# A change to a kernel

A Trainium2 kernel in raw Bass. Each change is traced through the code before it is run; then its result is given, and at the end why.

## The inputs

The reference program's inputs, by name, type and shape:

~~~text
x: float32 [8, 256, 128]
ctx_1024: float32 [8, 256, 128]
g_xattn: float32 [2]
g_ffn: float32 [2]
L0_xattn_Wq: float32 [128, 128]
L0_xattn_bq: float32 [128]
L0_xattn_Wk: float32 [128, 128]
L0_xattn_bk: float32 [128]
L0_xattn_Wv: float32 [128, 128]
L0_xattn_bv: float32 [128]
L0_xattn_Wo: float32 [128, 128]
L0_xattn_bo: float32 [128]
L0_ffn_integration_weight: float32 [128]
L0_ffn_mu: float32 [128]
L0_ffn_router_w1: float32 [128, 32]
L0_ffn_router_b1: float32 [32]
L0_ffn_router_w2: float32 [32, 8]
L0_ffn_router_b2: float32 [8]
L0_ffn_halt_w1: float32 [128, 32]
L0_ffn_halt_b1: float32 [32]
L0_ffn_halt_w2: float32 [32, 1]
L0_ffn_halt_b2: float32 [1]
L0_ffn_expert_w1: float32 [8, 256, 64]
L0_ffn_expert_b1: float32 [8, 64]
L0_ffn_expert_w2: float32 [8, 64, 384]
L0_ffn_expert_b2: float32 [8, 384]
L0_ffn_shared_w1: float32 [256, 64]
L0_ffn_shared_b1: float32 [64]
L0_ffn_shared_w2: float32 [64, 384]
L0_ffn_shared_b2: float32 [384]
L0_ffn_shared_weight: float32 []
L0_ffn_refine_w1: float32 [128, 256]
L0_ffn_refine_b1: float32 [256]
L0_ffn_refine_w2: float32 [256, 128]
L0_ffn_refine_b2: float32 [128]
L1_ffn_Wr: float32 [128, 8]
L1_ffn_br: float32 [8]
L1_ffn_W1: float32 [8, 128, 512]
L1_ffn_b1: float32 [8, 512]
L1_ffn_W2: float32 [8, 128, 512]
L1_ffn_b2: float32 [8, 512]
L1_ffn_W3: float32 [8, 512, 128]
L1_ffn_b3: float32 [8, 128]
~~~

## The kernel

This version passes the check below. Parts that the changes do not touch are left out, as marked.

~~~python
from contextlib import ExitStack
import concourse.bass as bass
from concourse import mybir
F32 = mybir.dt.float32
F32R = mybir.dt.float32r
BF16 = mybir.dt.bfloat16
U32 = mybir.dt.uint32
U16 = mybir.dt.uint16
F8 = mybir.dt.float8e4
ALU = mybir.AluOpType
ACT = mybir.ActivationFunctionType
AX = mybir.AxisListType
B, S, D = 8, 256, 128
T = B * S
P = 128
NT = T // P
CH = 512
NC = T // CH
TC = CH // P
BC = CH // S
H, HD = 16, 8
PAIRS = H // 2
GROUPS = H // 4
ROWS = 6 * HD
EPS = 1e-5
E = 8
HID = 64
DT = 0.1
FF = 512
MT = FF // P
ONE_BF16 = 0x3F80
CAP = 40.0
class Chain:
    def __init__(self, engine, semaphore):
        self.engine, self.semaphore, self.n = engine, semaphore, 0
    def then(self, instruction):
        instruction.then_inc(self.semaphore, 1)
        self.n += 1
    def wait(self):
        self.engine.wait_ge(self.semaphore, self.n)
def flamingo(nc, a, out):
    ctx = ExitStack()
    with ctx:
        def sb(name, shape, dt=F32):
            return ctx.enter_context(nc.sbuf_tensor(name, shape, dt))
        def sem(name):
            return ctx.enter_context(nc.semaphore(name))
# ... lines 48 to 53 left out
        meanvar = sb("meanvar", [P, NT, 2])
        rstd = sb("rstd", [P, NT])
        minus_half = sb("minus_half", [P, NT])
# ... lines 57 to 65 left out
        eb2 = sb("eb2", [P, 3 * D])
        choice_rows = sb("choice_rows", [P, 6])
        eb2_rest = sb("eb2_rest", [P, 3 * D])
        eb2_parts = sb("eb2_parts", [P, 2, 3 * D], BF16)
        eb2_rows = sb("eb2_rows", [P, 2, 3 * D], BF16)
# ... lines 71 to 81 left out
        fw2 = sb("fw2", [P, 2, D])
        iw = sb("iw", [P, D])
        fb2 = sb("fb2", [P, D])
        stage_a = ctx.enter_context(ExitStack())
        def sa(name, shape, dt=F32):
            return stage_a.enter_context(nc.sbuf_tensor(name, shape, dt))
# ... lines 88 to 110 left out
        def parts_view(memory):
            return memory[:, 0:3 * CH].bitcast(BF16).rearrange("p (s r n) -> p s r n", s=2, r=3)
# ... lines 113 to 116 left out
        def sm(name, shape, dt=F32):
            return stage_b.enter_context(nc.sbuf_tensor(name, shape, dt))
# ... lines 119 to 146 left out
        def sc(name, shape, dt=F32):
            return stage_c.enter_context(nc.sbuf_tensor(name, shape, dt))
# ... lines 149 to 178 left out
        stacked = nc.dram_tensor("stacked", [2, D, 6, T], BF16).ap()
        bank = [ctx.enter_context(nc.psum_tensor(f"bank{i}", [P, CH], F32)) for i in range(8)]
# ... lines 181 to 187 left out
        stats_ready = sem("stats_ready")
        rstd_ready = sem("rstd_ready")
# ... lines 190 to 193 left out
        xT_psum = sem("xT_psum")
# ... lines 195 to 213 left out
        y_psum = sem("y_psum")
        x1_ready = sem("x1_ready")
        dve_step = sem("dve_step")
        pool_step = sem("pool_step")
        out_done = sem("out_done")
        weights_in = sem("weights_in")
        route_zero = sem("route_zero")
        eb2_ready = sem("eb2_ready")
        selectors_in = sem("selectors_in")
        router_psum = sem("router_psum")
# ... lines 224 to 276 left out
        added = sem("added")
        fb2_ready = sem("fb2_ready")
        N_CONSTS = 9
        N_WEIGHTS = 23
        block = ctx.enter_context(nc.Block())
        def chunk(c):
            return slice(c * CH, (c + 1) * CH)
        def gate_use(it, c):
            return (4 + 3 * it) * c + 4 * NC * it
        @block.sync
        def _(sp):
# ... lines 288 to 292 left out
            for c in range(1, NC):
                sp.dma_start(x[:, c * TC:(c + 1) * TC, :], xv[:, c * TC:(c + 1) * TC, :]).then_inc(x_in[c], 16)
            for dst, src in ((rw1, "rw1"), (rw2, "rw2"), (rb1, "rb1"), (ew1, "ew1"), (eb1, "eb1"), (ew2, "ew2"), (eb2, "eb2"),
                             (choice_rows, "choice_rows"), (sw1, "sw1"), (sb1, "sb1"), (sw2, "sw2"), (sb2, "sb2"), (hw2, "hw2"),
                             (mu, "mu"), (iota24, "iota24"), (fw1, "fw1"), (fb1, "fb1"), (fw2, "fw2")):
                sp.dma_start(dst[:], a[src]).then_inc(weights_in, 16)
            for dst, src in ((rb2, "rb2"), (hb2, "hb2"), (iw, "iw"), (fb2, "fb2")):
                sp.dma_start(dst[:], a[src].partition_broadcast(P)).then_inc(weights_in, 16)
            sp.dma_start(shared_w[:, 0:1], a["shared_w"].partition_broadcast(P)).then_inc(weights_in, 16)
            for c in range(NC):
                sp.wait_ge(parts_ready, c + 1)
                pc = parts_of[c]
                for s, r0, r1, lo in ((0, 0, 3, 0), (0, 3, 4, 2), (0, 4, 6, 1)):
                    sp.dma_start(stacked[s, :, r0:r1, chunk(c)], pc[:, s, lo:lo + r1 - r0, :]).then_inc(stacked_out[c], 16)
                for r0, r1, part in ((0, 3, 2), (3, 5, 1), (5, 6, 0)):
                    sp.dma_start(stacked[1, :, r0:r1, chunk(c)],
                                 pc[:, 1, part:part + 1, :].to_broadcast([P, r1 - r0, CH])).then_inc(stacked_out[c], 16)
                sp.wait_ge(stacked_out[c], 96)
                sp.wait_ge(ks_zero, c + 1)
                for h in range(2):
                    rows = slice(ROWS * h, ROWS * h + ROWS)
                    view = stacked.rearrange("s (p a d) r n -> s a (d r) p n", a=2, d=HD)
                    sp.dma_start(qs[rows, :, chunk(c)], view[0, h, :, :, chunk(c)]).then_inc(stacks_in[c], 16)
                    sp.dma_start(ks[rows, :, h, chunk(c)], view[1, h, :, :, chunk(c)]).then_inc(stacks_in[c], 16)
                    sp.dma_start(ks[96:102, :, h, chunk(c)].bitcast(U16), a["max_rows"][h].rearrange("r (p n) -> r p n", p=PAIRS)).then_inc(stacks_in[c], 16)
            sp.wait_ge(x1_ready, B)
            sp.dma_start(choice_sel.bitcast(U16), a["choice_sel"]).then_inc(selectors_in, 16)
            sp.dma_start(weight_sel, a["weight_sel"]).then_inc(selectors_in, 16)
            sp.wait_ge(gate_psum, gate_use(1, NC))
            sp.dma_start(ctxT2[:], a["ctxT"]).then_inc(ctx2_in, 16)
            cv = a["ctx"].rearrange("(t p) f -> p t f", p=P)
            for c in range(NC):
                sp.dma_start(ctxm[:, c * TC:(c + 1) * TC, :], cv[:, c * TC:(c + 1) * TC, :]).then_inc(ctx2_in, 16)
            for dst, src in ((wr, a["wr"]), (br, a["br"].partition_broadcast(P)), (b12, a["b12"]), (b3, a["b3"]), (iota8, a["iota8"])):
                sp.dma_start(dst[:], src).then_inc(small2_in, 16)
            for e in range(E):
                if e >= 2:
                    sp.wait_ge(down_psum, NC * (e - 1))
                    sp.wait_ge(w12_ready, e - 1)
                sp.dma_start(w12[:, e % 2, 0, :], a["w1"][e]).then_inc(w_in[e], 16)
                sp.dma_start(w12[:, e % 2, 1, :], a["w2"][e]).then_inc(w_in[e], 16)
                sp.dma_start(w3[:, e % 2, :, :], a["w3"][e]).then_inc(w_in[e], 16)
            ov = out.rearrange("(t p) f -> p t f", p=P)
            for c in range(NC):
                sp.wait_ge(added, NC * (E - 1) + c + 1)
                sp.dma_start(ov[:, c * TC:(c + 1) * TC, :], x[:, c * TC:(c + 1) * TC, :]).then_inc(out_done, 16)
            sp.wait_ge(out_done, 16 * NC)
        @block.gpsimd
        def _(pool):
            steps = Chain(pool, pool_step)
            nc.gpsimd.memset(minus_half[:], -0.5)
            steps.then(nc.gpsimd.memset(v_aug[:], 1.0))
            for c in range(NC):
                nc.gpsimd.memset(ks[:, :, :, chunk(c)].bitcast(F32), 0.0).then_inc(ks_zero, 1)
            def rstd_of(norm):
                for c in range(NC):
                    pool.wait_ge(stats_ready, NC * norm + c + 1)
                    r = rstd[:, c * TC:(c + 1) * TC]
                    steps.then(nc.gpsimd.tensor_scalar(r, meanvar[:, c * TC:(c + 1) * TC, 1], EPS, None, ALU.add))
                    steps.wait()
                    nc.gpsimd.tensor_tensor(r, r, minus_half[:, 0:TC], ALU.pow).then_inc(rstd_ready, 1)
            rstd_of(0)
            pool.wait_ge(bo_gated, 1)
            for c in range(NC):
                pool.wait_ge(xn_ready, c + 1)
                xc = x[:, c * TC:(c + 1) * TC, :]
                nc.gpsimd.tensor_tensor(xc, xc, bo[:].rearrange("p (o f) -> p o f", o=1).to_broadcast([P, TC, D]), ALU.add).then_inc(xb_ready, 1)
            for b in range(B):
                if b % BC == 0:
                    pool.wait_ge(v_ready, b // BC + 1)
                if b >= BC:
                    pool.wait_ge(pv_done, GROUPS * (b - BC + 1))
                nc.gpsimd.tensor_copy(v_aug[:, b % BC, :, :, 0:HD], v_all[:, 2 * b:2 * b + 2, :, :]).then_inc(v_aug_ready, 1)
            pool.wait_ge(weights_in, 16 * N_WEIGHTS)
            for i in range(3):
                part = eb2_parts[:, 0, :]
                steps.then(nc.gpsimd.tensor_copy(part, eb2[:]))
                steps.wait()
                for k in range(2):
                    rows = choice_rows[:, 3 * k + i:3 * k + i + 1]
                    if i == 0:
                        steps.then(nc.gpsimd.tensor_scalar(eb2_rows[:, k, :], part, rows, None, ALU.mult))
                    else:
                        steps.then(nc.gpsimd.tensor_scalar(eb2_parts[:, 1, :], part, rows, None, ALU.mult))
                        steps.wait()
                        steps.then(nc.gpsimd.tensor_tensor(eb2_rows[:, k, :], eb2_rows[:, k, :], eb2_parts[:, 1, :], ALU.add))
                    steps.wait()
                if i < 2:
                    steps.then(nc.gpsimd.tensor_tensor(eb2[:], eb2[:], part, ALU.subtract))
                    steps.wait()
            pool.sem_inc(eb2_ready, 1)
            for i in range(2):
                nc.gpsimd.tensor_tensor(fw2[:, i, :], fw2[:, i, :], iw[:], ALU.mult)
            nc.gpsimd.tensor_tensor(fb2[:], fb2[:], iw[:], ALU.mult).then_inc(fb2_ready, 1)
            rstd_of(1)
            pool.wait_ge(x1_ready, B)
            nc.gpsimd.memset(route, 0.0).then_inc(route_zero, 1)
            for c in range(NC):
                pool.wait_ge(xn_ready, NC + c + 1)
                pool.wait_ge(xT_psum, NC + c + 1)
                pool.wait_ge(fb2_ready, 1)
                xc = xn[:, c * TC:(c + 1) * TC, :]
                steps.then(nc.gpsimd.tensor_tensor(xc, xc, fb2[:].rearrange("p (o f) -> p o f", o=1).to_broadcast([P, TC, D]), ALU.add))
            pool.wait_ge(chosen_ready, 16)
            for it in range(2):
                for c in range(NC):
                    n = it * NC + c
                    for j in range(4):
                        e = 4 * n + j
                        pool.wait_ge(gelu_done, 5 * n + j + 1)
                        nc.gpsimd.tensor_tensor(hidden[:, 1, j, c, :], unmasked[:, e % 2, :], chosen[:, 1, j, c, :], ALU.mult).then_inc(masked_second, 1)
            rstd_of(2)
            def split_weights(e):
                pool.wait_ge(w_in[e], 48)
                if e >= 2:
                    pool.wait_ge(up_psum, NC * MT * (e - 1))
                steps.then(nc.gpsimd.tensor_copy(w12_hi[:, e % 2, :, :], w12[:, e % 2, :, :]))
                steps.wait()
                nc.gpsimd.tensor_tensor(w12_lo[:, e % 2, :, :], w12[:, e % 2, :, :], w12_hi[:, e % 2, :, :].bitcast(F32),
                                        ALU.subtract).then_inc(w12_ready, 1)
            pool.wait_ge(x2_ready, NC)
            split_weights(0)
            rstd_of(3)
            for c in range(NC):
                pool.wait_ge(xT_ready, 3 * NC + c + 1)
                pool.wait_ge(xT_hi_ready, c + 1)
                nc.gpsimd.tensor_tensor(xT_lo[:, chunk(c)], xT[:, chunk(c)], xT_hi[:, chunk(c)].bitcast(F32), ALU.subtract).then_inc(xT_lo_ready, 1)
            for e in range(1, E):
                split_weights(e)
        @block.scalar
        def _(act):
# ... lines 424 to 428 left out
            for c in range(NC):
                act.wait_ge(xT_psum, c + 1)
                nc.scalar.copy(xT[:, chunk(c)], bank[4 * (c % 2)][:]).then_inc(xT_ready, 1)
                act.wait_ge(qkv_psum, c + 1)
# ... lines 433 to 440 left out
            for b in range(B):
                for h in range(H):
# ... lines 443 to 447 left out
                    act.wait_ge(s2_ready, H * b + h + 1)
                    if h == 4 and b == 0:
                        act.wait_ge(stacked_out[2], 96)
                    if h % 4 == 0 and g >= 2:
                        act.wait_ge(pv_done, g - 1)
                    nc.scalar.activation(probs[:, g % 2, h % 4, :, :], s2[h % 2][:].rearrange("p (k q) -> p k q", k=2), ACT.Exp,
                                         scale=float(HD) ** -0.5).then_inc(exp_done, 1)
            act.wait_ge(weights_in, 16 * N_WEIGHTS)
            for c in range(NC):
                act.wait_ge(xT_psum, NC + c + 1)
                nc.scalar.copy(xT[:, chunk(c)], bank[c][:]).then_inc(xT_ready, 1)
                act.wait_ge(router_psum, c + 1)
# ... lines 460 to 474 left out
            def gelus(it, c):
                n = NC * it + c
                for j in range(4):
                    e = 4 * n + j
                    act.wait_ge(hidden_psum, 5 * n + j + 1)
                    if e >= 2:
                        act.wait_ge(masked_first, e - 1)
                        act.wait_ge(masked_second, e - 1)
                    nc.scalar.activation(unmasked[:, e % 2, :], bank[(5 * n + j) % 2][:], ACT.Gelu, bias=eb1[:, j:j + 1]).then_inc(gelu_done, 1)
                act.wait_ge(hidden_psum, 5 * n + 5)
                nc.scalar.activation(shared_h[:, c, :], bank[(5 * n + 4) % 2][0:96, :], ACT.Gelu, bias=sb1[:, 0:1]).then_inc(gelu_done, 1)
            def softplus(it, c):
                for k in range(3):
                    u = 3 * (NC * it + c) + k
                    act.wait_ge(capped_ready, u + 1)
                    t = soft[:, k, c % 2, :]
                    steps.then(nc.scalar.activation(t, t, ACT.Exp))
                    steps.wait()
                    nc.scalar.activation(t, t, ACT.Ln, bias=1.0).then_inc(ln_done, 1)
            def sigmoids(it, c):
                n = NC * it + c
                if n:
                    act.wait_ge(state_ready, n)
                outs = [(halt, hb2[:, 0:1])] + [(sig_g[:, k, :], sb2[:, 2:3] if k == 0 else 0.0) for k in range(3)]
                if it:
                    outs += [(sig_a[:, k, :], sb2[:, 0:1] if k == 0 else 0.0) for k in range(3)]
                for i, (dst, bias) in enumerate(outs):
                    w = gate_use(it, c) + i
                    act.wait_ge(gate_psum, w + 1)
                    nc.scalar.activation(dst[:] if i == 0 else dst, bank[5 + w % 3][:], ACT.Sigmoid, bias=bias).then_inc(sigmoid_done, 1)
            for it in range(2):
                for c in range(NC):
# ... lines 507 to 513 left out
            for c in range(NC):
                for m in range(2):
                    act.wait_ge(refine_psum, 2 * c + m + 1)
                    if c >= 1 and m == 0:
                        act.wait_ge(refined_psum, c)
                    nc.scalar.activation(w2t[:, m, :], bank[m][:], ACT.Gelu, bias=fb1[:, m:m + 1]).then_inc(refine_h_ready, 1)
            for c in range(NC):
                act.wait_ge(xT_psum, 2 * NC + c + 1)
                nc.scalar.copy(xT[:, chunk(c)], bank[4 + c][:]).then_inc(xT_ready, 1)
            for b in range(B + 1):
# ... lines 524 to 536 left out
            for c in range(NC):
                act.wait_ge(xT_psum, 3 * NC + c + 1)
                nc.scalar.copy(xT[:, chunk(c)], bank[c][:]).then_inc(xT_ready, 1)
            for c in range(NC):
# ... lines 541 to 553 left out
        def _(dve):
            steps = Chain(dve, dve_step)
            def layer_norm_stats(c):
                for t in range(c * TC, (c + 1) * TC):
                    steps.then(nc.vector.bn_stats(stats[:, t, :], x[:, t, :]))
                steps.wait()
                for t in range(c * TC, (c + 1) * TC):
                    last = nc.vector.bn_aggr(meanvar[:, t, :], stats[:, t, :])
                last.then_inc(stats_ready, 1)
            def layer_norm_apply(c, n):
                dve.wait_ge(rstd_ready, n)
                for t in range(c * TC, (c + 1) * TC):
                    last = nc.vector.tensor_scalar(xn[:, t, :], x[:, t, :], meanvar[:, t, 0:1], rstd[:, t:t + 1],
                                                   ALU.subtract, ALU.mult)
                last.then_inc(xn_ready, 1)
            for c in range(NC):
                dve.wait_ge(x_in[c], 16)
                layer_norm_stats(c)
            dve.wait_ge(consts_in, 16 * N_CONSTS)
            steps.then(nc.vector.tensor_copy(identb[:], ident[:]))
            dve.wait_ge(tg_ready, 1)
            nc.vector.tensor_scalar(bo[:], bo[:], tg[:, 0:1], None, ALU.mult).then_inc(bo_gated, 1)
            for c in range(NC):
                layer_norm_apply(c, c + 1)
            for c in range(NC):
                dve.wait_ge(qkv_psum, c + 1)
                vb = bank[4 * (c % 2) + 3][:].rearrange("p (t f) -> p t f", f=D)
                nc.vector.tensor_tensor(v_all[:, c * TC:(c + 1) * TC].rearrange("p t h d -> p t (h d)"), vb,
                                        bv[:].rearrange("p (o f) -> p o f", o=1).to_broadcast([P, TC, D]), ALU.add).then_inc(v_ready, 1)
                for s in range(2):
                    pc = parts_of[c][:, s]
                    dve.wait_ge(qk_high, 4 * c + 2 * s + 2)
                    nc.vector.tensor_tensor(rest[:, s, :], qk[:, s, :], pc[:, 2, :], ALU.subtract).then_inc(qk_used, 1)
                    dve.wait_ge(qk_used, 2 * c + s + 1)
                    steps.then(nc.vector.tensor_copy(pc[:, 1, :], rest[:, s, :]))
                    steps.wait()
                    last = nc.vector.tensor_tensor(pc[:, 0, :], rest[:, s, :], pc[:, 1, :], ALU.subtract)
                    if s == 0:
                        steps.then(last)
                last.then_inc(parts_ready, 1)
            def maxima(b, p):
                n = PAIRS * b + p
                dve.wait_ge(s1_ready, n + 1)
                i, j = s1[n % 2]
                for h, bk in enumerate((i, j)):
                    last = nc.vector.tensor_reduce(negmax[:, p, h, :], bank[bk][:].rearrange("p (q k) -> p q k", q=2), AX.X, ALU.max, negate=True)
                last.then_inc(max_done, 1)
            def split_maxima(b):
                dve.wait_ge(max_done, PAIRS * (b + 1))
                if b:
                    dve.wait_ge(maxT_psum, 2 * b)
                hi, mid, lo = (max_parts[:, :, :, :, i].rearrange("p q r h -> p r h q") for i in range(3))
                steps.then(nc.vector.tensor_copy(hi, negmax[:]))
                steps.wait()
                steps.then(nc.vector.tensor_tensor(max_rest[:], negmax[:], hi, ALU.subtract))
                steps.wait()
                steps.then(nc.vector.tensor_copy(mid, max_rest[:]))
                steps.wait()
                nc.vector.tensor_tensor(lo, max_rest[:], mid, ALU.subtract).then_inc(max_parts_ready, 1)
            def normalise(b, half):
                n = 2 * b + half
                dve.wait_ge(pv_done, GROUPS * b + 2 * half + 2)
                if b >= 2 and half == 0:
                    dve.wait_ge(y_psum, b - 1)
                if n == 0:
                    dve.wait_ge(stacked_out[1], 96)
                if n:
                    dve.wait_ge(attn_ready, n)
                steps.then(nc.vector.transpose(sumsT[:].rearrange("p i r -> p (i r)"), o[half][:]))
                steps.wait()
                steps.then(nc.vector.reciprocal(recip[:], sumsT[:, :, HD]))
                steps.wait()
                steps.then(nc.vector.transpose(recips[:].rearrange("p a q -> p (a q)"), recip[:].rearrange("p (i o) -> p i o", o=1).to_broadcast([P, CH // 32, 32])))
                steps.wait()
                nc.vector.tensor_tensor(attnT[:, b % BC, 2 * half:2 * half + 2, :], o[half][:].rearrange("p (a q) -> p a q", a=2),
                                        recips[:], ALU.mult).then_inc(attn_ready, 1)
            def residual(b):
                dve.wait_ge(y_psum, b + 1)
                if b % BC == 0:
                    dve.wait_ge(xb_ready, b // BC + 1)
                xb = x[:, 2 * b:2 * b + 2, :].rearrange("p t f -> p (t f)")
                nc.vector.scalar_tensor_tensor(xb, s2[0][:, 0:2 * D], tg[:, 0:1], xb, ALU.mult, ALU.add).then_inc(x1_ready, 1)
            for p in range(PAIRS):
                maxima(0, p)
            split_maxima(0)
            for b in range(B):
                for p in range(PAIRS):
                    if p == 3 and b > 0:
                        residual(b - 1)
                    if p == 5 and b > 0 and b % BC == 0:
                        dve.wait_ge(x1_ready, b)
                        layer_norm_stats(b // BC - 1)
                    if b + 1 < B:
                        maxima(b + 1, p)
                if b + 1 < B:
                    split_maxima(b + 1)
                normalise(b, 0)
                normalise(b, 1)
            residual(B - 1)
            dve.wait_ge(x1_ready, B)
            layer_norm_stats(NC - 1)
            for c in range(NC):
                layer_norm_apply(c, NC + c + 1)
            dve.wait_ge(logits_psum, 1)
            dve.wait_ge(weights_in, 16 * N_WEIGHTS)
            steps.then(nc.vector.tensor_tensor(logits, bank[6][:, 0:NT * E].rearrange("p (t e) -> p t e", e=E),
                                               rb2[:].rearrange("p (o e) -> p o e", o=1).to_broadcast([P, NT, E]), ALU.add))
            steps.wait()
            for t in range(NT):
                steps.then(nc.vector.max(top[:, t, :], logits[:, t, :]))
            steps.wait()
            for t in range(NT):
                steps.then(nc.vector.max_index(top_at[:, t, :], top[:, t, :], logits[:, t, :]))
            nc.vector.tensor_tensor(gap, top[:, :, 1], top[:, :, 0], ALU.subtract).then_inc(gap_ready, 1)
            steps.wait()
            steps.then(nc.vector.tensor_copy(top_atf, top_at[:, :, 0:2]))
            steps.wait()
            dve.wait_ge(route_zero, 1)
            for k in range(2):
                nc.vector.tensor_tensor(route[:, :, 32 * k:32 * k + 24], iota24[:].rearrange("p (o e) -> p o e", o=1).to_broadcast([P, NT, 24]),
                                        top_atf[:, :, k:k + 1].to_broadcast([P, NT, 24]), ALU.is_equal)
            dve.wait_ge(exp_gap_ready, 1)
            steps.then(nc.vector.tensor_scalar(shared_w[:, 2:3], shared_w[:, 1:2], 1.0, None, ALU.add))
            steps.then(nc.vector.tensor_scalar(gap, w_first, 1.0, None, ALU.add))
            steps.wait()
            steps.then(nc.vector.reciprocal(shared_w[:, 2:3], shared_w[:, 2:3]))
            steps.then(nc.vector.reciprocal(gap, gap))
            steps.wait()
            steps.then(nc.vector.tensor_tensor(shared_w[:, 3:4], shared_w[:, 2:3], shared_w[:, 1:2], ALU.mult))
            steps.wait()
            steps.then(nc.vector.tensor_scalar(route[:, :, 64], gap, shared_w[:, 3:4], None, ALU.mult))
            steps.wait()
            nc.vector.tensor_tensor(route[:, :, 96], route[:, :, 64], w_first, ALU.mult).then_inc(route_ready, 1)
            for c in range(NC):
                dve.wait_ge(routeT_psum, c + 1)
                nc.vector.tensor_copy(routeT32[:, c, :], bank[c][:]).then_inc(routeT32_ready, 1)
# ... lines 690 to 695 left out
            def mask_first(it, c):
                for j in range(4):
                    e = 4 * (NC * it + c) + j
                    dve.wait_ge(gelu_done, 5 * (NC * it + c) + j + 1)
                    nc.vector.tensor_tensor(hidden[:, 0, j, c, :], unmasked[:, e % 2, :], chosen[:, 0, j, c, :], ALU.mult).then_inc(masked_first, 1)
            def softplus(it, c):
                def capped(k):
                    u = 3 * (NC * it + c) + k
                    dve.wait_ge(soft_psum, u + 1)
                    nc.vector.tensor_scalar(soft[:, k, c % 2, :], bank[2 + u % 3][:], sb2[:, 1:2] if k == 0 else 0.0, CAP,
                                            ALU.add, ALU.min).then_inc(capped_ready, 1)
                def uncapped(k):
                    u = 3 * (NC * it + c) + k
                    dve.wait_ge(ln_done, u + 1)
                    t = soft[:, k, c % 2, :]
                    nc.vector.scalar_tensor_tensor(t, bank[2 + u % 3][:], sb2[:, 1:2] if k == 0 else 0.0, t, ALU.add, ALU.max).then_inc(soft_done, 1)
                capped(0)
                capped(1)
# ... lines 714 to 717 left out
            def scale_first(c):
                s = [soft[:, k, c % 2, :] for k in range(3)]
                dve.wait_ge(soft_done, 3 * c + 3)
                steps.then(nc.vector.tensor_scalar(s[0], s[0], shared_w[:, 2:3], None, ALU.mult))
                steps.then(nc.vector.tensor_tensor(s[1], s[1], weight[:, 0, c, :], ALU.mult))
                steps.then(nc.vector.tensor_tensor(s[2], s[2], weight[:, 1, c, :], ALU.mult))
            def first_step(c):
# ... lines 725 to 728 left out
                steps.wait()
                steps.then(nc.vector.scalar_tensor_tensor(u, xc, mu[:, 0:1], halt[:], ALU.subtract, ALU.mult))
                dve.wait_ge(sigmoid_done, gate_use(0, c) + 2)
                steps.then(nc.vector.tensor_tensor(t[0], s[0], sig_g[:, 0, :], ALU.mult))
                steps.wait()
                steps.then(nc.vector.tensor_tensor(s[0], s[0], s[1], ALU.add))
                steps.wait()
                steps.then(nc.vector.tensor_tensor(s[0], s[0], s[2], ALU.add))
                steps.wait()
                steps.then(nc.vector.scalar_tensor_tensor(vc, s[0], -1.0, u, ALU.mult, ALU.mult))
                for k in range(1, 3):
                    dve.wait_ge(sigmoid_done, gate_use(0, c) + 2 + k)
                    steps.then(nc.vector.tensor_tensor(t[k], s[k], sig_g[:, k, :], ALU.mult))
                    steps.wait()
                    steps.then(nc.vector.tensor_tensor(t[0], t[0], t[k], ALU.add))
                    steps.wait()
                steps.then(nc.vector.scalar_tensor_tensor(t[0], t[0], -DT, u, ALU.mult, ALU.mult))
                steps.wait()
                nc.vector.tensor_tensor(xc, xc, t[0], ALU.add).then_inc(state_ready, 1)
            def scale_second(c):
                dve.wait_ge(soft_done, 3 * (NC + c) + 3)
                for k in range(3):
                    sk = soft[:, k, c % 2, :]
                    steps.then(nc.vector.scalar_tensor_tensor(sk, xT[:, chunk(c)], mu[:, 0:1], sk, ALU.subtract, ALU.mult))
            def second_step(c):
                s = [soft[:, k, c % 2, :] for k in range(3)]
                t = [w1t[:, k, :] for k in range(3)]
                xc, vc = xT[:, chunk(c)], v[:, c, :]
                for k in range(3):
                    dve.wait_ge(sigmoid_done, gate_use(1, c) + 2 + k)
                    gate = sig_g[:, k, :]
                    if k == 0:
                        steps.then(nc.vector.tensor_scalar(gate, gate, shared_w[:, 2:3], None, ALU.mult))
                    else:
                        steps.then(nc.vector.tensor_tensor(gate, gate, weight[:, k - 1, c, :], ALU.mult))
                for k in range(3):
                    dve.wait_ge(sigmoid_done, gate_use(1, c) + 5 + k)
                    steps.then(nc.vector.tensor_tensor(t[k], vc, sig_a[:, k, :], ALU.mult))
                    steps.wait()
                    steps.then(nc.vector.tensor_tensor(t[k], t[k], s[k], ALU.subtract))
                    steps.wait()
                    steps.then(nc.vector.tensor_tensor(t[k], t[k], sig_g[:, k, :], ALU.mult))
                    steps.wait()
                    if k:
                        steps.then(nc.vector.tensor_tensor(t[0], t[0], t[k], ALU.add))
                        steps.wait()
                steps.then(nc.vector.scalar_tensor_tensor(t[0], t[0], DT, halt[:], ALU.mult, ALU.mult))
                steps.wait()
                nc.vector.tensor_tensor(xc, xc, t[0], ALU.add).then_inc(state_ready, 1)
            for it in range(2):
                for c in range(NC):
                    mask_first(it, c)
                for c in range(0, NC, 2):
                    for d in (c, c + 1):
                        softplus(it, d)
                        (scale_second if it else scale_first)(d)
                    for d in (c, c + 1):
                        (second_step if it else first_step)(d)
            for c in range(NC):
                xc = x[:, c * TC:(c + 1) * TC, :].rearrange("p t f -> p (t f)")
                base = xn[:, c * TC:(c + 1) * TC, :].rearrange("p t f -> p (t f)")
                steps.then(nc.vector.scalar_tensor_tensor(xc, base, tg[:, 2:3], xc, ALU.mult, ALU.add))
                steps.wait()
                dve.wait_ge(refined_psum, c + 1)
                nc.vector.scalar_tensor_tensor(xc, bank[2 + c % 2][:], tg[:, 2:3], xc, ALU.mult, ALU.add).then_inc(x2_ready, 1)
                dve.wait_ge(x2_ready, c + 1)
                layer_norm_stats(c)
            for c in range(NC):
                layer_norm_apply(c, 2 * NC + c + 1)
            def fuse(b):
                dve.wait_ge(exp2_done, b + 1)
                steps.then(nc.vector.reciprocal(sums2[:, b, :], sums2[:, b, :]))
                steps.wait()
                steps.then(nc.vector.tensor_scalar(sums2[:, b, :], sums2[:, b, :], tg[:, 1:2], None, ALU.mult))
                steps.wait()
                dve.wait_ge(fused_psum, b + 1)
                for q in range(2):
                    xt = x[:, 2 * b + q, :]
                    last = nc.vector.scalar_tensor_tensor(xt, bank[4 + b % 2][:, q * D:(q + 1) * D], sums2[:, b, q:q + 1], xt, ALU.mult, ALU.add)
                last.then_inc(x3_ready, 1)
            for b in range(B + 2):
                if b < B:
                    dve.wait_ge(scores_psum, b + 1)
                    nc.vector.tensor_reduce(negmax2[:, b, :], bank[b % 2][:].rearrange("p (q k) -> p q k", q=2), AX.X, ALU.max,
                                            negate=True).then_inc(negmax2_ready, 1)
                if b > 1:
                    fuse(b - 2)
                    if b % BC == 1:
                        dve.wait_ge(x3_ready, b - 1)
                        layer_norm_stats(b // BC - 1)
            for c in range(NC):
                layer_norm_apply(c, 3 * NC + c + 1)
            dve.wait_ge(small2_in, 16 * 5)
            dve.wait_ge(logits2_psum, 1)
            steps.then(nc.vector.tensor_tensor(logits2[:], bank[6][:, 0:NT * E].rearrange("p (t e) -> p t e", e=E),
                                               br[:].rearrange("p (o e) -> p o e", o=1).to_broadcast([P, NT, E]), ALU.add))
            steps.wait()
            for t in range(NT):
                steps.then(nc.vector.max(top2[:, t, :], logits2[:, t, :]))
            steps.wait()
            for t in range(NT):
                steps.then(nc.vector.max_index(top2_at[:, t, :], top2[:, t, :], logits2[:, t, :]))
            nc.vector.tensor_tensor(gap2[:], top2[:, :, 1], top2[:, :, 0], ALU.subtract).then_inc(gap2_ready, 1)
            steps.wait()
            steps.then(nc.vector.tensor_copy(top2_atf[:], top2_at[:, :, 0:2]))
            steps.wait()
            for k in range(2):
                steps.then(nc.vector.tensor_tensor(is_top[:, k, :, :], iota8[:].rearrange("p (o e) -> p o e", o=1).to_broadcast([P, NT, E]),
                                                   top2_atf[:, :, k:k + 1].to_broadcast([P, NT, E]), ALU.is_equal))
            dve.wait_ge(w2nd_ready, 1)
            steps.then(nc.vector.tensor_scalar(gap2[:], w_top[:, 1, :], 1.0, None, ALU.add))
            steps.wait()
            steps.then(nc.vector.reciprocal(gap2[:], gap2[:]))
            steps.wait()
            steps.then(nc.vector.tensor_scalar(w_top[:, 0, :], gap2[:], tg[:, 3:4], None, ALU.mult))
            steps.wait()
            steps.then(nc.vector.tensor_tensor(w_top[:, 1, :], w_top[:, 1, :], w_top[:, 0, :], ALU.mult))
            steps.wait()
            for k in range(2):
                steps.then(nc.vector.tensor_tensor(is_top[:, k, :, :], is_top[:, k, :, :],
                                                   w_top[:, k, :].rearrange("p (t o) -> p t o", o=1).to_broadcast([P, NT, E]), ALU.mult))
            steps.wait()
            nc.vector.tensor_tensor(share[:], is_top[:, 0, :, :], is_top[:, 1, :, :], ALU.add).then_inc(share_ready, 1)
            for c in range(NC):
                dve.wait_ge(bias3_psum, c + 1)
                xc = x[:, c * TC:(c + 1) * TC, :].rearrange("p t f -> p (t f)")
                nc.vector.tensor_tensor(xc, xc, bank[6 + c % 2][:], ALU.add).then_inc(bias3_added, 1)
            dve.wait_ge(share_ready, 1)
            dve.wait_ge(bias3_added, NC)
            def add_expert(k):
                e, c = k // NC, k % NC
                dve.wait_ge(down_psum, k + 1)
                if k >= NC:
                    dve.wait_ge(added, k - NC + 1)
                for t in range(TC):
                    xt = x[:, c * TC + t, :]
                    last = nc.vector.scalar_tensor_tensor(xt, bank[4 + k % 2][:, t * D:(t + 1) * D], share[:, c * TC + t, e:e + 1], xt,
                                                          ALU.mult, ALU.add)
                last.then_inc(added, 1)
            for n in range(E * NC * MT):
                e, k, m = n // (NC * MT), n // MT, n % MT
                dve.wait_ge(silu_done, n + 1)
                if k >= 2 and m == 0:
                    dve.wait_ge(down_psum, k - 1)
                nc.vector.scalar_tensor_tensor(gated[:, k % 2, m, :], bank[2 * (n % 2) + 1][:], b12[:, 1, e, m:m + 1], silu_g[:, n % 2, :],
                                               ALU.add, ALU.mult).then_inc(gated_ready, 1)
                if m == 1 and k > 0:
                    add_expert(k - 1)
            add_expert(E * NC - 1)
        @block.tensor
        def _(pe):
            pe.wait_ge(consts_in, 16 * N_CONSTS)
            for c in range(NC):
# ... lines 882 to 886 left out
                for t in range(TC):
                    last = nc.tensor.transpose(bk[0][:, t * P:(t + 1) * P], xn[:, c * TC + t, :], ident[:])
                last.then_inc(xT_psum, 1)
                if c == 0:
                    pe.wait_ge(ctx_in, 16)
# ... lines 892 to 897 left out
            def scores_by_query(b, p):
                n = PAIRS * b + p
                if n >= 2:
                    pe.wait_ge(max_done, n - 1)
                for h in range(2):
                    for q in range(2):
                        last = nc.tensor.matmul(bank[s1[n % 2][h]][:, q * S:(q + 1) * S],
                                                qs[0:96, p, b * S + q * P:b * S + (q + 1) * P],
                                                ks[0:96, p, h, b * S:(b + 1) * S], start=True, stop=True)
                last.then_inc(s1_ready, 1)
            def transpose_maxima(b, half):
                if half == 0:
                    pe.wait_ge(max_parts_ready, b + 1)
                dst = bank[s1[half][0]][:].bitcast(BF16)
                for i in range(4):
                    for q in range(2):
                        last = nc.tensor.transpose(dst[96:102, i * S + q * P:i * S + (q + 1) * P],
                                                   max_parts[:, q, 4 * half + i, :, :].rearrange("p h r -> p (h r)"), identb[:])
                last.then_inc(maxT_psum, 1)
            def scores_by_key(b, h):
                n = H * b + h
                if n >= 2:
                    pe.wait_ge(exp_done, n - 1)
                for k in range(2):
                    last = nc.tensor.matmul(s2[h % 2][:, k * S:(k + 1) * S],
                                            ks[0:102, h // 2, h % 2, b * S + k * P:b * S + (k + 1) * P],
                                            qs[0:102, h // 2, b * S:(b + 1) * S], start=True, stop=True)
                last.then_inc(s2_ready, 1)
            def weigh_values(b, g):
                pe.wait_ge(exp_done, H * b + 4 * g + 4)
                if g % 2 == 0 and b:
                    pe.wait_ge(attn_ready, 2 * (b - 1) + g // 2 + 1)
                for k in range(2):
                    for j in range(4):
                        last = nc.tensor.matmul(o[g // 2][32 * j:32 * j + 32, (g % 2) * S:(g % 2 + 1) * S],
                                                v_aug[:, b % BC, k, 4 * g + j, :], probs[:, g % 2, j, k, :],
                                                start=(k == 0), stop=(k == 1), skip_group_check=True)
                last.then_inc(pv_done, 1)
            def project(b):
                pe.wait_ge(attn_ready, 2 * b + 2)
                for q in range(2):
                    for g in range(GROUPS):
                        last = nc.tensor.matmul(s2[0][:, q * D:(q + 1) * D], attnT[:, b % BC, g, q * P:(q + 1) * P], wo[:, g, :],
                                                start=(g == 0), stop=(g == GROUPS - 1))
                last.then_inc(y_psum, 1)
# ... lines 943 to 947 left out
            for b in range(B):
# ... lines 949 to 952 left out
                if (b + 1) % BC == 0 and b + 1 < B:
                    pe.wait_ge(stacks_in[(b + 1) // BC], 96)
                pe.wait_ge(v_aug_ready, b + 1)
                for h in range(H):
                    if h in (0, 3, H // 2):
                        pe.wait_ge(maxT_ready, 2 * b + 1 + (h > 0))
                    if h == 6 and b > 0:
                        pe.wait_ge(exp_done, H * b + 5)
                        project(b - 1)
                        pe.wait_ge(x1_ready, b)
                    scores_by_key(b, h)
                    if h % 2 == 1 and b + 1 < B:
# ... lines 965 to 968 left out
            project(B - 1)
            pe.wait_ge(weights_in, 16 * N_WEIGHTS)
            pe.wait_ge(x1_ready, B)
            pe.wait_ge(selectors_in, 32)
            def transpose_tiles(c, src, count, norm):
                pe.wait_ge(xn_ready, NC * norm + c + 1)
                for t in range(TC):
                    last = nc.tensor.transpose(bank[c][:, t * P:(t + 1) * P], src[:, c * TC + t, :], ident[:])
                last.then_inc(count, 1)
# ... lines 978 to 1011 left out
            pe.wait_ge(routeT32_ready, NC + 4 * NC)
            pe.wait_ge(eb2_ready, 1)
            def hidden_units(it, c):
                n = NC * it + c
                if it:
                    pe.wait_ge(state_ready, c + 1)
                for j in range(5):
# ... lines 1019 to 1028 left out
                    last.then_inc(hidden_psum, 1)
            def controller(dst, k, part, c):
                cols = slice(part * D, (part + 1) * D)
                if k == 0:
                    return nc.tensor.matmul(dst, sw2[:, cols], shared_h[:, c, :], start=True, stop=True)
                nc.tensor.matmul(dst, eb2_rows[:, k - 1, cols], routeT[:, c, :], start=True, stop=False)
                for j in range(4):
                    last = nc.tensor.matmul(dst, ew2[:, j, cols], hidden[:, k - 1, j, c, :], start=False, stop=(j == 3))
                return last
            def soft_parts(it, c):
                n = NC * it + c
                pe.wait_ge(gelu_done, 5 * n + 5)
                pe.wait_ge(masked_first, 4 * n + 4)
                pe.wait_ge(masked_second, 4 * n + 4)
                for k in range(3):
                    u = 3 * n + k
                    if u >= 3:
                        pe.wait_ge(soft_done, u - 2)
                    controller(bank[2 + u % 3][:], k, 1, c).then_inc(soft_psum, 1)
            def gate_parts(it, c):
                for i in range(7 if it else 4):
                    w = gate_use(it, c) + i
                    if w >= 3:
                        pe.wait_ge(sigmoid_done, w - 2)
                    dst = bank[5 + w % 3][:]
                    if i == 0:
                        last = nc.tensor.matmul(dst, hw2[:], shared_h[:, c, :], start=True, stop=True)
                    else:
                        last = controller(dst, (i - 1) % 3, 2 if i < 4 else 0, c)
                    last.then_inc(gate_psum, 1)
            for it in range(2):
                for c in range(NC):
                    hidden_units(it, c)
                for c in range(0, NC, 2):
# ... lines 1063 to 1065 left out
                    gate_parts(it, c + 1)
            pe.wait_ge(fb2_ready, 1)
            for c in range(NC):
                pe.wait_ge(state_ready, NC + c + 1)
# ... lines 1070 to 1082 left out
                last.then_inc(refined_psum, 1)
            def transpose_chunk(c, norm, first):
                pe.wait_ge(xn_ready, NC * norm + c + 1)
                for t in range(TC):
                    last = nc.tensor.transpose(bank[first + c][:, t * P:(t + 1) * P], xn[:, c * TC + t, :], ident[:])
                last.then_inc(xT_psum, 1)
            pe.wait_ge(soft_done, 6 * NC)
            pe.wait_ge(sigmoid_done, gate_use(1, NC))
# ... lines 1091 to 1167 left out
            def down(k):
                e, c = k // NC, k % NC
                pe.wait_ge(gated_ready, MT * (k + 1))
                if k >= 2:
                    pe.wait_ge(added, k - 1)
                for t in range(TC):
                    for m in range(MT):
                        last = nc.tensor.matmul(bank[4 + k % 2][:, t * D:(t + 1) * D], gated[:, k % 2, m, t * P:(t + 1) * P],
                                                w3[:, e % 2, m, :], start=(m == 0), stop=(m == MT - 1))
                last.then_inc(down_psum, 1)
# ... lines 1178 to 1182 left out
def lay_out(i, np):
# ... lines 1184 to 1187 left out
    rows = np.zeros((2, 6, PAIRS * CH), np.uint16)
# ... lines 1189 to 1191 left out
    choice_rows = np.zeros((P, 6), np.float32)
    choice_sel = np.zeros((P, 2, 4, P), np.uint16)
    weight_sel = np.zeros((P, 2, P), np.float32)
    eb2 = np.zeros((P, 3 * D), np.float32)
# ... lines 1196 to 1209 left out
    return {
# ... lines 1211 to 1216 left out
        "shared_w": f["shared_weight"].reshape(1), "iota24": np.broadcast_to(np.tile(np.arange(E, dtype=np.float32), 3), (P, 24)),
# ... lines 1218 to 1230 left out
_OUTS = [((8, 256, 128), 'float32')]
def kernel(**inputs):
# ... lines 1233 to 1242 left out
    for name, v in arrays.items():
        v = c(v)
        feed[f"in_{name}_dram"] = v
        a[name] = nc.dram_tensor(f"in_{name}_dram", v.shape, _mybir.dt.from_np(v.dtype), kind="ExternalInput").ap()
    out = nc.dram_tensor("out_0_dram", (T, D), F32, kind="ExternalOutput").ap()
# ... lines 1248 to 1251 left out
~~~

## The check

Each version is built for the chip and then run in the instruction-level simulator with its race detector on. The run must end, and the outputs must be finite and agree with the reference within bounds. A version can fail by a data race, a semaphore race, a deadlock, NaN or inf, wrong values, a read of memory that it has not written, or a refusal by the build. The simulator fills memory that was never written with NaN and refuses most reads of bytes that still belong to an earlier tile.

## Change 1, to the kernel above

~~~diff
--- before.py
+++ after.py
@@ -344,47 +344,55 @@
             steps.then(nc.gpsimd.memset(v_aug[:], 1.0))
             for c in range(NC):
                 nc.gpsimd.memset(ks[:, :, :, chunk(c)].bitcast(F32), 0.0).then_inc(ks_zero, 1)
+            def rstd_of_chunk(norm, c):
+                pool.wait_ge(stats_ready, NC * norm + c + 1)
+                r = rstd[:, c * TC:(c + 1) * TC]
+                steps.then(nc.gpsimd.tensor_scalar(r, meanvar[:, c * TC:(c + 1) * TC, 1], EPS, None, ALU.add))
+                steps.wait()
+                nc.gpsimd.tensor_tensor(r, r, minus_half[:, 0:TC], ALU.pow).then_inc(rstd_ready, 1)
             def rstd_of(norm):
                 for c in range(NC):
-                    pool.wait_ge(stats_ready, NC * norm + c + 1)
-                    r = rstd[:, c * TC:(c + 1) * TC]
-                    steps.then(nc.gpsimd.tensor_scalar(r, meanvar[:, c * TC:(c + 1) * TC, 1], EPS, None, ALU.add))
-                    steps.wait()
-                    nc.gpsimd.tensor_tensor(r, r, minus_half[:, 0:TC], ALU.pow).then_inc(rstd_ready, 1)
+                    rstd_of_chunk(norm, c)
             rstd_of(0)
             pool.wait_ge(bo_gated, 1)
             for c in range(NC):
                 pool.wait_ge(xn_ready, c + 1)
                 xc = x[:, c * TC:(c + 1) * TC, :]
                 nc.gpsimd.tensor_tensor(xc, xc, bo[:].rearrange("p (o f) -> p o f", o=1).to_broadcast([P, TC, D]), ALU.add).then_inc(xb_ready, 1)
+            def scale_weights():
+                pool.wait_ge(weights_in, 16 * N_WEIGHTS)
+                for i in range(3):
+                    part = eb2_parts[:, 0, :]
+                    steps.then(nc.gpsimd.tensor_copy(part, eb2[:]))
+                    steps.wait()
+                    for k in range(2):
+                        rows = choice_rows[:, 3 * k + i:3 * k + i + 1]
+                        if i == 0:
+                            steps.then(nc.gpsimd.tensor_scalar(eb2_rows[:, k, :], part, rows, None, ALU.mult))
+                        else:
+                            steps.then(nc.gpsimd.tensor_scalar(eb2_parts[:, 1, :], part, rows, None, ALU.mult))
+                            steps.wait()
+                            steps.then(nc.gpsimd.tensor_tensor(eb2_rows[:, k, :], eb2_rows[:, k, :], eb2_parts[:, 1, :], ALU.add))
+                        steps.wait()
+                    if i < 2:
+                        steps.then(nc.gpsimd.tensor_tensor(eb2[:], eb2[:], part, ALU.subtract))
+                        steps.wait()
+                pool.sem_inc(eb2_ready, 1)
+                for i in range(2):
+                    nc.gpsimd.tensor_tensor(fw2[:, i, :], fw2[:, i, :], iw[:], ALU.mult)
+                nc.gpsimd.tensor_tensor(fb2[:], fb2[:], iw[:], ALU.mult).then_inc(fb2_ready, 1)
             for b in range(B):
                 if b % BC == 0:
                     pool.wait_ge(v_ready, b // BC + 1)
                 if b >= BC:
                     pool.wait_ge(pv_done, GROUPS * (b - BC + 1))
                 nc.gpsimd.tensor_copy(v_aug[:, b % BC, :, :, 0:HD], v_all[:, 2 * b:2 * b + 2, :, :]).then_inc(v_aug_ready, 1)
-            pool.wait_ge(weights_in, 16 * N_WEIGHTS)
-            for i in range(3):
-                part = eb2_parts[:, 0, :]
-                steps.then(nc.gpsimd.tensor_copy(part, eb2[:]))
-                steps.wait()
-                for k in range(2):
-                    rows = choice_rows[:, 3 * k + i:3 * k + i + 1]
-                    if i == 0:
-                        steps.then(nc.gpsimd.tensor_scalar(eb2_rows[:, k, :], part, rows, None, ALU.mult))
-                    else:
-                        steps.then(nc.gpsimd.tensor_scalar(eb2_parts[:, 1, :], part, rows, None, ALU.mult))
-                        steps.wait()
-                        steps.then(nc.gpsimd.tensor_tensor(eb2_rows[:, k, :], eb2_rows[:, k, :], eb2_parts[:, 1, :], ALU.add))
-                    steps.wait()
-                if i < 2:
-                    steps.then(nc.gpsimd.tensor_tensor(eb2[:], eb2[:], part, ALU.subtract))
-                    steps.wait()
-            pool.sem_inc(eb2_ready, 1)
-            for i in range(2):
-                nc.gpsimd.tensor_tensor(fw2[:, i, :], fw2[:, i, :], iw[:], ALU.mult)
-            nc.gpsimd.tensor_tensor(fb2[:], fb2[:], iw[:], ALU.mult).then_inc(fb2_ready, 1)
-            rstd_of(1)
+                if b == 1:
+                    scale_weights()
+                if b > BC and b % BC == 0:
+                    rstd_of_chunk(1, b // BC - 2)
+            rstd_of_chunk(1, NC - 2)
+            rstd_of_chunk(1, NC - 1)
             pool.wait_ge(x1_ready, B)
             nc.gpsimd.memset(route, 0.0).then_inc(route_zero, 1)
             for c in range(NC):
@@ -640,9 +648,12 @@
                 for p in range(PAIRS):
                     if p == 3 and b > 0:
                         residual(b - 1)
-                    if p == 5 and b > 0 and b % BC == 0:
-                        dve.wait_ge(x1_ready, b)
-                        layer_norm_stats(b // BC - 1)
+                    if b > 1 and b % BC == 1:
+                        if p == 1:
+                            dve.wait_ge(x1_ready, b - 1)
+                            layer_norm_stats(b // BC - 1)
+                        if p == 4:
+                            layer_norm_apply(b // BC - 1, NC + b // BC)
                     if b + 1 < B:
                         maxima(b + 1, p)
                 if b + 1 < B:
@@ -652,8 +663,7 @@
             residual(B - 1)
             dve.wait_ge(x1_ready, B)
             layer_norm_stats(NC - 1)
-            for c in range(NC):
-                layer_norm_apply(c, NC + c + 1)
+            layer_norm_apply(NC - 1, 2 * NC)
             dve.wait_ge(logits_psum, 1)
             dve.wait_ge(weights_in, 16 * N_WEIGHTS)
             steps.then(nc.vector.tensor_tensor(logits, bank[6][:, 0:NT * E].rearrange("p (t e) -> p t e", e=E),
@@ -793,8 +803,9 @@
                 nc.vector.scalar_tensor_tensor(xc, bank[2 + c % 2][:], tg[:, 2:3], xc, ALU.mult, ALU.add).then_inc(x2_ready, 1)
                 dve.wait_ge(x2_ready, c + 1)
                 layer_norm_stats(c)
-            for c in range(NC):
-                layer_norm_apply(c, 2 * NC + c + 1)
+                if c:
+                    layer_norm_apply(c - 1, 2 * NC + c)
+            layer_norm_apply(NC - 1, 3 * NC)
             def fuse(b):
                 dve.wait_ge(exp2_done, b + 1)
                 steps.then(nc.vector.reciprocal(sums2[:, b, :], sums2[:, b, :]))
@@ -816,8 +827,10 @@
                     if b % BC == 1:
                         dve.wait_ge(x3_ready, b - 1)
                         layer_norm_stats(b // BC - 1)
-            for c in range(NC):
-                layer_norm_apply(c, 3 * NC + c + 1)
+                    if b % BC == 0 and b > BC:
+                        dve.wait_ge(xT_psum, 3 * NC)
+                        layer_norm_apply(b // BC - 2, 3 * NC + b // BC - 1)
+            layer_norm_apply(NC - 1, 4 * NC)
             dve.wait_ge(small2_in, 16 * 5)
             dve.wait_ge(logits2_psum, 1)
             steps.then(nc.vector.tensor_tensor(logits2[:], bank[6][:, 0:NT * E].rearrange("p (t e) -> p t e", e=E),
~~~

### Trace

1. The diff, hunk by hunk.
   - Pool: `rstd_of_chunk(norm, c)` is factored out (stats_ready, rstd, rstd_ready).
   - Pool: `scale_weights()` moves from after the v_aug loop to `b == 1` (weights_in, eb2, eb2_parts, eb2_rows, fw2, fb2, eb2_ready, fb2_ready).
   - Pool: the norm-1 rstd chunks 0 and 1 run inside the loop, and chunks 2 and 3 run after it.
   - DVE attention: stats move from `p == 5` of even b to `p == 1` of odd b > 1. The apply of chunks 0 to 2 is new at `p == 4` (xn, xn_ready).
   - DVE after attention: only chunk 3 is applied.
   - DVE norm 2: apply(c-1) runs inside the x2 loop.
   - DVE norm 3: apply runs at b = 4, 6, 8 behind `dve.wait_ge(xT_psum, 3 * NC)`. Chunk 3 comes after.

2. Constants: NC=4, TC=4, BC=2, B=8, GROUPS=4. Norm-1 stats run as follows.
   - b=3, p=1: wait x1_ready >= 2, stats(0). residual(0) ran at b=1 and residual(1) at b=2, both at p=3, so the count is 2 and both batches of chunk 0 are final.
   - b=5: wait 4, stats(1).
   - b=7: wait 6, stats(2).
   - After the loop: wait 8, stats(3).

   stats_ready goes 5, 6, 7, 8 in chunk order, as `NC * norm + c + 1` asks.

3. Apply indices: b=3 gives chunk 0, n = 4+1 = 5. b=5 gives chunk 1, n=6. b=7 gives chunk 2, n=7. The tail gives chunk 3, n=8. At b=7 the p loop still runs although `maxima` is skipped, so chunk 2 is handled. Each chunk is applied exactly once.

4. Can DVE at b=3, p=4 wait for ever on rstd_ready >= 5? Pool gives it after the copy for b=4, which needs v_ready >= 3 and pv_done >= 4*(4-2+1) = 12. v_ready reached 4 before attention on DVE. DVE ran normalise(2, 1) at the end of b=2, and that waited pv_done >= 8+2+2 = 12. Both are met.
   - b=5: Pool needs 4*5 = 20 for the copy of b=6. normalise(4, 1) waited 16+4 = 20.
   - b=7: Pool needs 24 for the copy of b=7. normalise(6, 1) waited 28, above 24.

   Then `rstd_of_chunk(1, NC - 2)` finds stats_ready 7. No cycle closes here.

5. Can Pool, placed in the loop, hold the v_aug copies PE needs? After copy 4 it waits stats_ready >= 5, which DVE posts at b=3, p=1. That needs y_psum for batch 1, already waited by residual(1). After copy 6 it waits stats_ready >= 6, posted at b=5, p=1, when copy 5 is long finished. Batches 4 and 6 are copied before these waits. PE needs copy 5 for the values of batch 5, consumed after stats(0). No cycle.

6. `scale_weights()` at b=1 waits weights_in >= 16*23. The SP list holds 18 direct loads, 4 broadcasts and shared_w, which is 23. All are issued before SP's first `parts_ready` wait, so the early wait cannot depend on v_aug. Its targets eb2, eb2_parts, eb2_rows, fw2 and fb2 are `sb` tensors of the outer context, not of a stage. Their readers wait eb2_ready or fb2_ready. The chained steps move with their waits, and `pool.sem_inc` still follows `steps.wait()`. The Pool instruction after it, a v_aug copy, shares no buffer with it.

7. Who still reads xn chunk 0 when it is overwritten at b=3? The norm-0 reader is the PE transpose. DVE waited qkv_psum 1 to 4 before splitting q and k, and the transposes precede those matmuls. The Trainium skill states that matmuls complete in program order, so those reads are over.

8. Could xn share bytes with a parts buffer whose DMA is outstanding? The definition of parts_of is left out. `parts_view` takes `memory[:, 0:3 * CH]`, 1536 columns of a 2-D tensor, while xn is indexed as `xn[:, t, :]` with 16 by 128. The slice would not fit it directly. The printed lines give no alias, so this stays an unseen residue.

9. PE may now see xn_ready >= 5 early. Before norm-1 transposes it waits `x1_ready, B` and `selectors_in`. x1_ready 8 follows residual(7), the last DVE read of s2[0], and the normalise reads before it. The ACT exps of batch 7 precede its PV. Overwriting banks 0 to 3 is safe. Pool's fb2 addition still waits xn_ready and xT_psum for each chunk.

10. rstd and meanvar: Pool rewrites rstd chunk 0 after stats_ready 5, and DVE posts that after its norm-0 applies. The Trainium skill calls the VectorE queue strict FIFO but says its drain does not make a read-after-write safe. Here the applies read meanvar only after DVE stats → stats_ready → Pool → rstd_ready, a completion chain, so it is ordered.

11. Norm 2, c=0: stats_ready becomes 9. c=1: stats 10, then apply(0, 9). c=2: apply(1, 10). c=3: apply(2, 11). Tail: apply(3, 12). Pool's `rstd_of(2)` needs only stats_ready 9 to 12, so there is no cycle. xn chunk c-1 was last read as `base` in the previous trip, and `steps.wait()` covers that read. The next trip reads chunk c+1. Norm-1 transposes of xn lie behind xT_psum 8, which Pool waited for before the masks that fed this stage.

12. With xn_ready 9 early, PE can transpose into bank 4 while DVE reads banks 2 and 3 for later chunks. The banks are disjoint. Banks 4 to 7 are freed by `soft_done, 6 * NC` and `sigmoid_done`. ACT overwrites xT chunk 0 only after its refine gelus and xT_psum 9, and PE issues that transpose after the refine matmuls. The order of the PE lines after 1091 is left out. Chunk 3's transpose still waits for xn_ready 12, after every bank 2/3 read.

13. Norm 3: b=3 stats(0), b=4 apply(0, 12+2-1=13). b=5 stats(1), b=6 apply(1, 14). b=7 stats(2), b=8 apply(2, 15). b=9 stats(3), tail apply(3, 16). The WAR against norm-2 transposes of xn is closed by xT_psum >= 12. That value counts four each for norms 0, 1 and 2, and xn_ready 12 came before this loop, so PE can reach it.

14. Does DVE at b=4 depend on a blocked Pool? `rstd_of(3)` sits after `split_weights(0)`, which needs x2_ready 4 and w_in[0] = 48. SP issues those loads after gate_psum with no DVE wait in between for e=0. It is reachable.

15. Norm-3 transposes go into banks, one of whose earlier guards was the late xn_ready. ACT's xT copies are all four in a loop and end on xT_psum 16, which still needs xn_ready 16 after fuse(7). Down-projection into bank 4 waits gated_ready, produced by DVE after fuse(7). PE reaches the transposes only after its own score and fuse work. The waits inside that part are unseen, but each score bank must be read before its fused matmul can run.

16. Nothing printed breaks. The riskiest new access is the norm-3 write of xn inside the fuse loop, closed by `dve.wait_ge(xT_psum, 3 * NC)`. Next is the write of xn at b=3 during attention, closed by the qkv_psum waits. What remains is hidden aliasing or hidden PE ordering. The forecast is that the version passes.

Verdict before the run: it passes the check (chance of passing: 87 in 100).

### Result

The version passed the check.

## Why change 1 passed

A near version deadlocked:

~~~text
DeadlockException: Deadlock detected!
simulate(): machine quiescent with 29 timeline(s) still parked — deadlock:
  core 0 I-145: parked on SemWait { wait: SyncWait { sync_type: semaphore, id: 140, ant_name: Some("x1_ready"), wait_mode: sem_ge_imm, wait_value: Some(8), wait_reg: None }, receive_overhead_ns: 0 }
  core 0 I-2067: parked on SemWait { wait: SyncWait { sync_type: semaphore, id: 108, ant_name: Some("rstd_ready"), wait_mode: sem_ge_imm, wait_value: Some(5), wait_reg: None }, receive_overhead_ns: 7 }
[cut]
~~~

From that version to this one (the hunks that bear on the fault; one other is left out):

~~~diff
--- before.py
+++ after.py
@@ -345,11 +345,13 @@
             for c in range(NC):
                 nc.gpsimd.memset(ks[:, :, :, chunk(c)].bitcast(F32), 0.0).then_inc(ks_zero, 1)
+            def rstd_of_chunk(norm, c):
+                pool.wait_ge(stats_ready, NC * norm + c + 1)
+                r = rstd[:, c * TC:(c + 1) * TC]
+                steps.then(nc.gpsimd.tensor_scalar(r, meanvar[:, c * TC:(c + 1) * TC, 1], EPS, None, ALU.add))
+                steps.wait()
+                nc.gpsimd.tensor_tensor(r, r, minus_half[:, 0:TC], ALU.pow).then_inc(rstd_ready, 1)
             def rstd_of(norm):
                 for c in range(NC):
-                    pool.wait_ge(stats_ready, NC * norm + c + 1)
-                    r = rstd[:, c * TC:(c + 1) * TC]
-                    steps.then(nc.gpsimd.tensor_scalar(r, meanvar[:, c * TC:(c + 1) * TC, 1], EPS, None, ALU.add))
-                    steps.wait()
-                    nc.gpsimd.tensor_tensor(r, r, minus_half[:, 0:TC], ALU.pow).then_inc(rstd_ready, 1)
+                    rstd_of_chunk(norm, c)
             rstd_of(0)
             pool.wait_ge(bo_gated, 1)
@@ -364,26 +388,10 @@
                     pool.wait_ge(pv_done, GROUPS * (b - BC + 1))
                 nc.gpsimd.tensor_copy(v_aug[:, b % BC, :, :, 0:HD], v_all[:, 2 * b:2 * b + 2, :, :]).then_inc(v_aug_ready, 1)
-            pool.wait_ge(weights_in, 16 * N_WEIGHTS)
-            for i in range(3):
-                part = eb2_parts[:, 0, :]
-                steps.then(nc.gpsimd.tensor_copy(part, eb2[:]))
-                steps.wait()
-                for k in range(2):
-                    rows = choice_rows[:, 3 * k + i:3 * k + i + 1]
-                    if i == 0:
-                        steps.then(nc.gpsimd.tensor_scalar(eb2_rows[:, k, :], part, rows, None, ALU.mult))
-                    else:
-                        steps.then(nc.gpsimd.tensor_scalar(eb2_parts[:, 1, :], part, rows, None, ALU.mult))
-                        steps.wait()
-                        steps.then(nc.gpsimd.tensor_tensor(eb2_rows[:, k, :], eb2_rows[:, k, :], eb2_parts[:, 1, :], ALU.add))
-                    steps.wait()
-                if i < 2:
-                    steps.then(nc.gpsimd.tensor_tensor(eb2[:], eb2[:], part, ALU.subtract))
-                    steps.wait()
-            pool.sem_inc(eb2_ready, 1)
-            for i in range(2):
-                nc.gpsimd.tensor_tensor(fw2[:, i, :], fw2[:, i, :], iw[:], ALU.mult)
-            nc.gpsimd.tensor_tensor(fb2[:], fb2[:], iw[:], ALU.mult).then_inc(fb2_ready, 1)
-            rstd_of(1)
+                if b == 1:
+                    scale_weights()
+                if b > BC and b % BC == 0:
+                    rstd_of_chunk(1, b // BC - 2)
+            rstd_of_chunk(1, NC - 2)
+            rstd_of_chunk(1, NC - 1)
             pool.wait_ge(x1_ready, B)
             nc.gpsimd.memset(route, 0.0).then_inc(route_zero, 1)
~~~

The most fragile point is DVE's new `layer_norm_apply(b // BC - 1, NC + b // BC)` at b=3, p=4, which waits for rstd_ready >= 5. Pool runs its instructions in program order, so that value must come before any copy that needs later DVE work. `if b > BC and b % BC == 0:` with `rstd_of_chunk(1, b // BC - 2)` posts it right after copy 4. Copy 4 needs pv_done >= 12, which `normalise(2, 1)` had already waited for.

In the near version `rstd_of(1)` follows the whole copy loop. Copy 7 needs pv_done >= 24, hence batch 5's PV. Its `weigh_values` needs attn_ready >= 9, which DVE posts in `normalise(4, 0)`, after the parked apply. That closes a cycle: DVE, Pool, PE, DVE. Pool probably stops earlier, at copy 5 (pv_done >= 16), but this depends on left-out PE lines.

The message's `rstd_ready` wait of 5 matches DVE's apply. The `x1_ready` wait of 8 is likely SP's, a victim, because residual(7) never runs. The rule comes from the code's waits, and the message confirms that rstd_ready 5 never came.

The original kernel also had `rstd_of(1)` last, but applied norm 1 only after DVE's attention loop. A chip run is not run.

The trace in hindsight. The forecast was right. Step 4 decided it, with 12 against 12, 20 against 20 and 28 against 24 for pv_done; step 5 checked the reverse direction. Those are the waits the near version closes into a cycle. Recounted: 18 + 4 + 1 = 23 loads, norm-1 applies 5 to 8, norm-2 9 to 12, norm-3 13 to 16. Step 8 (where the parts buffers lie), part of step 12 (PE order) and step 15 (score banks and PE order) rested on left-out lines. The pass shows that none of these doubts produced a fault in the simulator; it settles nothing about the chip. Step 16 ranked xn overwrites as riskiest, while the near version broke on the wait closed in step 4.

To carry over. When a consumer's wait is moved earlier into a pipelined loop, check that the producing engine posts that value before any wait of its own that needs the consumer's later iterations.
